# Expert numbers for the TensorE loop packed eight to a word in the slot table, loaded once per loop round and unpacked with shifts

A Trainium2 kernel in raw Bass, reviewed for correctness before it was run.

## The reference

~~~python
import numpy as np
import jax
import jax.numpy as jnp
def _softmax(x, axis=-1):
    return jax.nn.softmax(x, axis=axis)
def _gelu(x):
    return jax.nn.gelu(x, approximate=True)
def _silu(x):
    return jax.nn.silu(x)
def _sigmoid(x):
    return jax.nn.sigmoid(x)
def _layernorm(x, axis=-1, eps=1e-05):
    m = jnp.mean(x, axis=axis, keepdims=True)
    v = jnp.var(x, axis=axis, keepdims=True)
    return (x - m) / jnp.sqrt(v + eps)
def _scatter_add(tgt, idx, src, axis=0):
    return tgt.at[idx].add(src)
def _segment_sum(src, seg, n):
    return jax.ops.segment_sum(src, seg, n)
kernel_name = 'mk_vit_tower_d1_tok_img512_r4_301ed6'
def setup_inputs(seed: int=0):
    np.random.seed(seed)
    _w = jnp.asarray
    def _rec_inputs():
        import jax
        import jax.numpy as jnp
        _rk = jax.random.key(seed)
        x = -0.000190493 + 0.999948 * jax.random.normal(jax.random.fold_in(_rk, 1), (128, 2, 104, 104), jnp.float32)
        return x
    x = _rec_inputs()
    def _L0_tok_setup():
        import jax, jax.numpy as jnp
        import numpy as np
        HP = 4
        PATCH = 8
        EPS = 1e-07
        def _shifts(x):
            h, w = (x.shape[2], x.shape[3])
            pad2 = ((0, 0), (0, 0))
            left_up = jnp.pad(x[:, :, HP:, :w - HP], pad2 + ((0, HP), (HP, 0)))
            right_up = jnp.pad(x[:, :, HP:, HP:], pad2 + ((0, HP), (0, HP)))
            left_down = jnp.pad(x[:, :, :h - HP, :w - HP], pad2 + ((HP, 0), (HP, 0)))
            right_down = jnp.pad(x[:, :, :h - HP, HP:], pad2 + ((HP, 0), (0, HP)))
            return (left_up, right_up, left_down, right_down)
        key = jax.random.key(seed)
        k1, k2, k3, k4 = jax.random.split(key, 4)
        B, C, S = (128, 2, 104)
        embed_dim = 128
        x = jax.random.normal(k1, (B, C, S, S), dtype=jnp.float32)
        gamma = 1.0 + 0.05 * jax.random.normal(k2, (10, S, S), dtype=jnp.float32)
        beta = 0.05 * jax.random.normal(k3, (10, S, S), dtype=jnp.float32)
        W = 0.02 * jax.random.normal(k4, (embed_dim, 10, PATCH, PATCH), dtype=jnp.float32)
        b = jnp.zeros((embed_dim,), dtype=jnp.float32)
        return {'x': x, 'gamma': gamma, 'beta': beta, 'W': W, 'b': b}
    _L0_tok_all = _L0_tok_setup()
    _L0_tok_in = {k: v for k, v in _L0_tok_all.items() if k in ('gamma', 'beta', 'W', 'b')}
    del _L0_tok_all
    def _L0_attn_setup():
        import jax, jax.numpy as jnp
        import numpy as np
        B, S, D_IN, UNITS = (8, 512, 128, 128)
        def _glorot(key, fan_in, fan_out):
            limit = np.sqrt(6.0 / (fan_in + fan_out)).astype(np.float32)
            return jax.random.uniform(key, (fan_in, fan_out), jnp.float32, -limit, limit)
        key = jax.random.key(seed)
        kq, kwq, kwv, kwk = jax.random.split(key, 4)
        return {'query': jax.random.normal(kq, (B, S, D_IN), jnp.float32), 'Wq': _glorot(kwq, D_IN, UNITS), 'Wv': _glorot(kwv, D_IN, UNITS), 'Wk': _glorot(kwk, D_IN, UNITS)}
    _L0_attn_all = _L0_attn_setup()
    _L0_attn_in = {k: v for k, v in _L0_attn_all.items() if k in ('Wq', 'Wv', 'Wk')}
    del _L0_attn_all
    def _L0_ffn_setup():
        import jax, jax.numpy as jnp
        import numpy as np
        B, S, D, F, E = (4, 512, 128, 512, 8)
        key = jax.random.key(seed)
        k = jax.random.split(key, 5)
        x = jax.random.normal(k[0], (B, S, D), dtype=jnp.float32)
        Ws = jax.random.normal(k[1], (D, E), dtype=jnp.float32) * 0.02
        bs = jnp.zeros((E,), dtype=jnp.float32)
        W1 = jax.random.normal(k[2], (E, D, F), dtype=jnp.float32) * 0.02
        b1 = jnp.zeros((E, F), dtype=jnp.float32)
        W2 = jax.random.normal(k[3], (E, F, D), dtype=jnp.float32) * 0.02
        b2 = jnp.zeros((E, D), dtype=jnp.float32)
        return {'x': x, 'Ws': Ws, 'bs': bs, 'W1': W1, 'b1': b1, 'W2': W2, 'b2': b2}
    _L0_ffn_all = _L0_ffn_setup()
    _L0_ffn_in = {k: v for k, v in _L0_ffn_all.items() if k in ('Ws', 'bs', 'W1', 'b1', 'W2', 'b2')}
    del _L0_ffn_all
    return {'x': x, 'L0_tok_gamma': _L0_tok_in['gamma'], 'L0_tok_beta': _L0_tok_in['beta'], 'L0_tok_W': _L0_tok_in['W'], 'L0_tok_b': _L0_tok_in['b'], 'L0_attn_Wq': _L0_attn_in['Wq'], 'L0_attn_Wv': _L0_attn_in['Wv'], 'L0_attn_Wk': _L0_attn_in['Wk'], 'L0_ffn_Ws': _L0_ffn_in['Ws'], 'L0_ffn_bs': _L0_ffn_in['bs'], 'L0_ffn_W1': _L0_ffn_in['W1'], 'L0_ffn_b1': _L0_ffn_in['b1'], 'L0_ffn_W2': _L0_ffn_in['W2'], 'L0_ffn_b2': _L0_ffn_in['b2']}
def reference(x, L0_tok_gamma, L0_tok_beta, L0_tok_W, L0_tok_b, L0_attn_Wq, L0_attn_Wv, L0_attn_Wk, L0_ffn_Ws, L0_ffn_bs, L0_ffn_W1, L0_ffn_b1, L0_ffn_W2, L0_ffn_b2):
    import jax
    import jax.numpy as jnp
    def _L0_tok_ref(x, gamma, beta, W, b):
        import jax, jax.numpy as jnp
        import numpy as np
        HP = 4
        PATCH = 8
        EPS = 1e-07
        def _shifts(x):
            h, w = (x.shape[2], x.shape[3])
            pad2 = ((0, 0), (0, 0))
            left_up = jnp.pad(x[:, :, HP:, :w - HP], pad2 + ((0, HP), (HP, 0)))
            right_up = jnp.pad(x[:, :, HP:, HP:], pad2 + ((0, HP), (0, HP)))
            left_down = jnp.pad(x[:, :, :h - HP, :w - HP], pad2 + ((HP, 0), (HP, 0)))
            right_down = jnp.pad(x[:, :, :h - HP, HP:], pad2 + ((HP, 0), (0, HP)))
            return (left_up, right_up, left_down, right_down)
        lu, ru, ld, rd = _shifts(x)
        concat = jnp.concatenate((x, lu, ru, ld, rd), axis=1)
        mean = jnp.mean(concat, axis=(1, 2, 3), keepdims=True)
        var = jnp.var(concat, axis=(1, 2, 3), keepdims=True)
        normed = (concat - mean) * jax.lax.rsqrt(var + EPS)
        normed = normed * gamma[None] + beta[None]
        y = jax.lax.conv_general_dilated(normed, W, window_strides=(PATCH, PATCH), padding='VALID', dimension_numbers=('NCHW', 'OIHW', 'NCHW'))
        y = y + b[None, :, None, None]
        B, E = (y.shape[0], y.shape[1])
        y = y.reshape(B, E, -1).transpose(0, 2, 1)
        return y
    def _L0_attn_ref(query, Wq, Wv, Wk):
        import jax, jax.numpy as jnp
        import numpy as np
        B, S, D_IN, UNITS = (8, 512, 128, 128)
        def _glorot(key, fan_in, fan_out):
            limit = np.sqrt(6.0 / (fan_in + fan_out)).astype(np.float32)
            return jax.random.uniform(key, (fan_in, fan_out), jnp.float32, -limit, limit)
        q = jax.nn.sigmoid(jnp.einsum('bsd,du->bsu', query, Wq))
        k = jax.nn.sigmoid(jnp.einsum('bsd,du->bsu', query, Wv))
        v = jax.nn.sigmoid(jnp.einsum('bsd,du->bsu', query, Wk))
        d_in = query.shape[-1]
        score = jnp.einsum('bqu,bku->bqk', q, k) / jnp.sqrt(jnp.float32(d_in))
        s = score.shape[1]
        masked = jnp.where(jnp.triu(jnp.ones((s, s), bool)), -jnp.inf, score)
        rest = jax.nn.softmax(masked[:, 1:, :], axis=-1)
        attn = jnp.concatenate([jnp.zeros((score.shape[0], 1, s), score.dtype), rest], axis=1)
        return jnp.einsum('bqk,bku->bqu', attn, v)
    def _L0_ffn_ref(x, Ws, bs, W1, b1, W2, b2):
        import jax, jax.numpy as jnp
        import numpy as np
        B, S, D, F, E = (4, 512, 128, 512, 8)
        Bb, Ss, Dd = x.shape
        xt = x.reshape(-1, Dd)
        logits = xt @ Ws + bs
        probs = jax.nn.softmax(logits, axis=-1)
        prob_max = jnp.max(probs, axis=-1)
        routes = jnp.argmax(probs, axis=-1)
        onehot = jax.nn.one_hot(routes, W1.shape[0], dtype=xt.dtype)
        def expert_ffn(w1, bb1, w2, bb2):
            h = jax.nn.gelu(xt @ w1 + bb1, approximate=False)
            return h @ w2 + bb2
        y = jax.vmap(expert_ffn)(W1, b1, W2, b2)
        out = jnp.einsum('te,etd->td', onehot, y)
        out = out * prob_max[:, None]
        return out.reshape(Bb, Ss, Dd)
    h = _L0_tok_ref(x, L0_tok_gamma, L0_tok_beta, L0_tok_W, L0_tok_b)
    h = h + _L0_attn_ref(_layernorm(h, axis=-1), L0_attn_Wq, L0_attn_Wv, L0_attn_Wk)
    h = h + _L0_ffn_ref(_layernorm(h, axis=-1), L0_ffn_Ws, L0_ffn_bs, L0_ffn_W1, L0_ffn_b1, L0_ffn_W2, L0_ffn_b2)
    return h
_drawn_inputs = setup_inputs
def setup_inputs(seed=0):
    import zlib
    import numpy as np
    out = dict(_drawn_inputs(seed))
    spreads = {'L0_tok_b': (0.0, 0.1),
     'L0_ffn_bs': (0.0, 0.439),
     'L0_ffn_b1': (0.0, 0.8),
     'L0_ffn_b2': (0.0, 0.336)}
    factors = {'L0_attn_Wq': 8.0, 'L0_attn_Wv': 8.0, 'L0_ffn_W1': 4.314, 'L0_ffn_W2': 3.905}
    for name, (base, spread) in spreads.items():
        noise = np.random.default_rng([zlib.crc32(name.encode()), seed]).standard_normal(out[name].shape)
        drawn = base * np.exp(spread * noise) if base else spread * noise
        out[name] = jnp.asarray(drawn.astype(out[name].dtype))
    for name, factor in factors.items():
        out[name] = (out[name] * factor).astype(out[name].dtype)
    return out
~~~

## The kernel before

This version passed the check below.

Parts that the change does not touch are left out, as marked.

~~~python
from contextlib import ExitStack
import numpy as np
import concourse.bass as bass
from concourse import mybir
F32 = mybir.dt.float32
BF16 = mybir.dt.bfloat16
F16 = mybir.dt.float16
I32 = mybir.dt.int32
ALU = mybir.AluOpType
ACT = mybir.ActivationFunctionType
AX = mybir.AxisListType
IMAGES = 128
D = 128
GRID = 13
TOKENS = GRID * GRID
ALL = IMAGES * TOKENS
VARIANTS = 5
PIXELS = 10 * 104 * 104
TOK_EPS = 1e-7
LN_EPS = 1e-5
GROUP_AT = [0, 4, 7, 10]
GROUP_N = [4, 3, 3, 3]
GROUPS = len(GROUP_AT)
ROW_UNROLL = 4
PARTS = 12
CHUNKS = [(0, 3), (3, 6), (6, 9), (9, 12), (12, 13)]
RUNS = [(0, 0, 1), (0, 1, 3), (1, 3, 6), (2, 6, 9), (3, 9, 12), (4, 12, 13)]
PE_CHUNK = 3
PAIRS = IMAGES // 2
HEAD = 105
TAIL = TOKENS - HEAD
PAIR = 2 * TOKENS
EXPERTS = 8
F = 512
FC = F // 128
SLOT = 256
REGION = ALL + SLOT
DUMMY = EXPERTS * REGION
SLOTS = (ALL + EXPERTS * (SLOT - 1)) // SLOT
PAY = D + 4
NOBODY = 1 << 20
SLOT_UNROLL = 8
OUT_RING = 4
W_SCALE = 64.0
MASKED = -30000.0
SCORE_SCALE = 0.25 / float(np.sqrt(np.float32(D)))
C_ID, C_UP, C_TRI, C_TRIT, C_MULT = 0, 128, 256, 384, 448
C_DESC, C_RUN0, C_ID0, C_HALF, C_SLOT = 457, 465, 473, 476, 478
C_END = C_SLOT + SLOTS
def constants():
    c = np.zeros((128, C_END), np.float32)
    k = np.arange(128)
    c[:, C_ID:C_ID + 128] = np.eye(128)
    c[:, C_UP:C_UP + 128] = k[:, None] < k[None, :]
    c[:, C_TRI:C_TRI + 128] = np.where(k[:, None] < k[None, :], 0.0, MASKED)
    c[:, C_TRIT:C_TRIT + 64] = np.where(k[:, None] % 64 < k[None, :64], 0.0, MASKED)
    r, s = k // 64, k // 32 % 2
    for a in range(3):
        for b in range(3):
            over = 2 - ((a == 0) & (r == 0)) - ((a == 2) & (r == 1))
            across = 2 - ((b == 0) & (s == 0)) - ((b == 2) & (s == 1))
            c[:, C_MULT + 3 * a + b] = 1 + over * across
    e = np.arange(EXPERTS)
    c[:, C_DESC:C_DESC + EXPERTS] = EXPERTS - e
    c[:, C_RUN0:C_RUN0 + EXPERTS] = e * REGION
    c[:, C_ID0] = k
    c[:, C_ID0 + 1] = TOKENS + k
    c[:, C_ID0 + 2] = np.where(k < TAIL, HEAD + k, TOKENS + HEAD + k - TAIL)
    c[:, C_HALF] = np.where(k == 0, 0.0, 0.5)
    c[:, C_HALF + 1] = 0.5
    c[:, C_SLOT:C_END] = np.arange(SLOTS)
    return c
def own_wait(eng, sem, value, passed):
    if not isinstance(value, int):
        value = eng.to_reg(value)
    eng.wait_ge(passed, 1)
    eng.wait_ge(sem, value)
class Kept:
    def __init__(self, nc):
        def sb(name, shape, dt=F32):
            return nc.alloc_sbuf_tensor(name, shape, dt)
        def dram(name, shape, dt=F32):
            return nc.dram_tensor(name, shape, dt, kind="Internal").ap()
        self.banks = [nc.alloc_psum_tensor(f"bank{i}", [128, 512], F32) for i in range(8)]
# ... lines 85 to 96 left out
    def col(self, at, n=1):
        return self.const[:, at:at + n]
class TokenizerRows:
    def __init__(self, nc, ctx, kept, a):
        self.xa = ctx.enter_context(nc.sbuf_tensor("x_aligned", [128, 2, GRID * IMAGES], F32))
        self.xo = ctx.enter_context(nc.sbuf_tensor("x_offset", [128, 4, (GRID + 1) * IMAGES], F32))
        self.gbr = ctx.enter_context(nc.sbuf_tensor("parts_row", [PARTS, 2, GRID * D], BF16))
        self.s_xa = [nc.alloc_semaphore(f"x_aligned_loaded{i}") for i in range(2)]
        self.s_xo = [nc.alloc_semaphore(f"x_offset_loaded{i}") for i in range(4)]
        self.s_gb = [nc.alloc_semaphore(f"parts_row_loaded{i}") for i in range(2)]
        self.xa_d = a["x_al"].rearrange("p r c b -> p (r c b)")
        self.xo_d = a["x_off"].rearrange("p r c b -> p (r c b)")
        self.gb_d = kept.gb
    def load_xa(self, eng, row, n):
        w = GRID * IMAGES
        eng.dma_start(self.xa[:, n % 2, :], self.xa_d[:, bass.ds(row * w, w)]).then_inc(self.s_xa[n % 2], 16)
    def load_parts(self, eng, row, n):
        w = GRID * D
        eng.dma_start(self.gbr[:, n % 2, :], self.gb_d[:, bass.ds(row * w, w)]).then_inc(self.s_gb[n % 2], 16)
    def load_xo(self, eng, row, n):
        w = (GRID + 1) * IMAGES
        eng.dma_start(self.xo[:, n % 4, :], self.xo_d[:, bass.ds(row * w, w)]).then_inc(self.s_xo[n % 4], 16)
def image_statistics(nc, kept, hnT, tok, rows_in, a):
    with ExitStack() as ctx:
        def sb(name, shape, dt=F32):
            return ctx.enter_context(nc.sbuf_tensor("stats_" + name, shape, dt))
        def sem(name):
            return nc.alloc_semaphore("stats_" + name)
        ROW = GRID * IMAGES
# ... lines 126 to 128 left out
        X_RUNS = [run for run in RUNS if run[0] < PE_CHUNK]
# ... lines 130 to 152 left out
        T_AT, T_N = [0, 128], [128, TOKENS - 128]
        def squares(c):
            lo, hi = CHUNKS[c]
            return sq[:, c % 2, 0:(hi - lo) * ROW].rearrange("p (r c b) -> p r c b", c=GRID, b=IMAGES)
        with nc.Block() as block:
            @block.sync
            def _(sp_):
# ... lines 160 to 203 left out
            def _(dve):
# ... lines 205 to 207 left out
                dve.wait_ge(s_b, 16)
                steps = 0
                def link(ins):
                    nonlocal steps
                    steps += 1
                    ins.then_inc(s_ch, 1)
                    dve.wait_ge(s_ch, steps)
                for j in range(2):
                    n = T_N[j]
                    ps = gb_ps[0:n, 256 * j:256 * j + 256].rearrange("p (q e) -> p q e", q=2)
                    r = [t[0:n, j, :, :] for t in (rest, rest2, rest3)]
                    nc.vector.tensor_copy(r[0][:, 0, :], ps[:, 0, :])
                    link(nc.vector.scalar_tensor_tensor(out=r[0][:, 1, :], in0=ps[:, 1, :],
                                                        scalar=kept.const[0:n, C_HALF + j:C_HALF + j + 1],
                                                        in1=b_tok[0:n, :], op0=ALU.add, op1=ALU.add))
                    link(nc.vector.tensor_copy(part[0:n, j, :, 0, :], r[0]))
                    link(nc.vector.tensor_tensor(r[1], r[0], part[0:n, j, :, 0, :], ALU.subtract))
                    link(nc.vector.tensor_copy(part[0:n, j, :, 1, :], r[1]))
                    link(nc.vector.tensor_tensor(r[2], r[1], part[0:n, j, :, 1, :], ALU.subtract))
                    link(nc.vector.tensor_copy(part[0:n, j, :, 2, :], r[2]))
                def reduce_x(chunk):
                    for n, (c, first, end) in enumerate(X_RUNS):
                        if c == chunk:
                            dve.wait_ge(s_x[c], 16)
                            nc.vector.tensor_reduce(red[:, n, :], x[:, first:end, 1:GRID - 1, :]
                                                    .rearrange("p r c b -> p b r c"), AX.XY, ALU.add)\
                                .then_inc(s_xred, 1)
                def reduce_squares(chunk):
                    for n, (c, first, end) in enumerate(RUNS):
                        if c == chunk:
                            dve.wait_ge(s_sq, c + 1)
                            at = CHUNKS[c][0]
                            nc.vector.tensor_reduce(red[:, len(X_RUNS) + n, :],
                                                    squares(c)[:, first - at:end - at, 1:GRID - 1, :]
                                                    .rearrange("p r c b -> p b r c"), AX.XY, ALU.add)\
                                .then_inc(s_sqred, 1)
                for c in range(len(CHUNKS)):
# ... lines 245 to 329 left out
def tokenizer(nc, kept, hnT, tok, rows_in):
    with ExitStack() as ctx:
        def sb(name, shape, dt=F32):
            return ctx.enter_context(nc.sbuf_tensor("tok_" + name, shape, dt))
        def sem(name):
            return nc.alloc_semaphore("tok_" + name)
# ... lines 336 to 352 left out
        RD = GRID * D
        def rows(eng, row):
            row(0, 0)
            with eng.Fori(0, (GRID - 1) // ROW_UNROLL) as i:
                for j in range(1, ROW_UNROLL + 1):
                    row(i, j)
        def lagged(i, j, g, lag):
            n = GROUPS * j + g - lag
            return None if n < 0 else (i, n // GROUPS, n % GROUPS)
        def drained(step, lag):
            i, j = (GRID - 1) // ROW_UNROLL - 1, ROW_UNROLL
            for n in range(lag):
                step(*lagged(i, j + 1, n, lag))
        def weights_free(eng, i, j, pj):
            before = GRID if pj == GRID - 1 else 4 if pj < 3 else 3
            if GRID * j + pj - before >= 0:
                eng.wait_ge(s_tok, GRID * (ROW_UNROLL * i + j) + pj - before + 1)
        def slot(pj):
            return 3 if pj == GRID - 1 else pj % 3
# ... lines 372 to 539 left out
def attention(nc, kept, hnT, ffn, a):
    with ExitStack() as ctx:
        def sb(name, shape, dt=F32):
            return ctx.enter_context(nc.sbuf_tensor("attn_" + name, shape, dt))
        def sem(name):
            return nc.alloc_semaphore("attn_" + name)
        RING = 4
# ... lines 547 to 575 left out
        N = [HEAD, HEAD, 128]
# ... lines 577 to 587 left out
        INITS = 19
        CHOICE, PLACE = 6, 5
        LAST = 5
        PEEL, UNROLL = 7, RING
        LOOPS = (PAIRS - PEEL) // UNROLL
        W_PARTS = FC
        W1_STEP, W2_STEP = 2, PAIRS - UNROLL * LOOPS
        def w_part(j, live):
            for w, first, here in ((0, W1_STEP, True), (1, W2_STEP, not live(0))):
                if here and first <= j < first + W_PARTS:
                    c, n = j - first, EXPERTS * D
                    hi, lo = (ffn[name][c][:, :] for name in (("w2_hi", "w2_lo") if w else ("w1_hi", "w1_lo")))
                    return w_ffn[:, c * n:(c + 1) * n], hi, lo, W_PARTS * w + c + 1
        def steps(eng, step):
            for n in range(PEEL):
                step(0, n, lambda lag, n=n: n >= lag)
# ... lines 604 to 608 left out
        with nc.Block() as block:
            @block.sync
            def _(sp):
                def load(i, j):
# ... lines 613 to 618 left out
                    for k in range(2):
                        sp.dma_start(hin[TAIL * k:TAIL * (k + 1), j % 2, 2, :], h[bass.ds(2 * p + k, 1), HEAD * D:]
                                     .rearrange("b (t e) -> (b t) e", e=D)).then_inc(s_hin[j % 2], 16)
                def step(i, j, live):
                    if live(0):
                        load(i, j)
# ... lines 625 to 633 left out
            def _(pool):
                pool.wait_ge(s_init, INITS)
                last_row = pool.to_reg(DUMMY - 1)
                def rstd(i, j):
# ... lines 638 to 640 left out
                    if j >= 1:
                        pool.wait_ge(s_rs, p)
                    nc.gpsimd.tensor_tensor(ve[:, :], o[:, :, D + 1], eps[:, :], ALU.add).then_inc(s_pool, 1)
                    if j >= RING:
                        number = o[:, :, D + 3].bitcast(I32)
# ... lines 646 to 648 left out
                def scatter(i, j):
                    p = RING * i + j
                    own_wait(pool, s_placed, p + 1, s_init)
                    for k in range(3):
                        n = N[k]
                        nc.gpsimd.indirect_dma_start(
# ... lines 655 to 657 left out
                            bounds_check=last_row, oob_is_err=False).then_inc(s_sc[j % RING], 16)
                def step(i, j, live):
                    if live(3):
                        rstd(i, j - 3)
# ... lines 662 to 667 left out
            def _(act):
# ... lines 669 to 715 left out
                def exp_logits(i, j):
                    p = RING * i + j
                    act.wait_ge(s_choice, CHOICE * p + 3)
                    nc.scalar.activation(ex[:, j % 2, :, :], d[:, :, :], ACT.Exp).then_inc(s_ex, 1)
                def step(i, j, live):
                    if live(4):
                        copy_xT(i, j - 4)
# ... lines 723 to 739 left out
            def _(dve):
# ... lines 741 to 790 left out
                def shifts(i, j):
# ... lines 792 to 796 left out
                    nc.vector.scalar_tensor_tensor(out=shift[:, :], in0=o[:, :, D], scalar=-1.0, in1=o[:, :, D + 1],
                                                   op0=ALU.mult, op1=ALU.mult).then_inc(s_shift, 1)
                def over_tiles(t):
                    return t[:, :].unsqueeze(1).broadcast_to([128, 3, EXPERTS])
                def over_experts(t):
                    return t[:, :].unsqueeze(2).broadcast_to([128, 3, EXPERTS])
                def place(i, j):
                    p = RING * i + j
# ... lines 805 to 808 left out
                    if j >= 1:
                        dve.wait_ge(s_placed, p)
                    nc.vector.tensor_tensor(rr[:, :, :], rk, over_tiles(run), ALU.add).then_inc(s_place, 1)
                    dve.wait_ge(s_ex, p + 1)
                    nc.vector.tensor_reduce(se[:, 0, :], ex[:, j % 2, :, :], AX.X, ALU.add).then_inc(s_place, 1)
                    dve.wait_ge(s_place, done + 1)
                    nc.vector.tensor_tensor(rro[:, :, :], rr[:, :, :], oh[:, j % 2, :, :], ALU.mult)\
                        .then_inc(s_place, 1)
                    dve.wait_ge(s_place, done + 2)
                    nc.vector.tensor_scalar(se[:, 1, :], se[:, 0, :], W_SCALE, None, ALU.mult).then_inc(s_place, 1)
                    dve.wait_ge(s_place, done + 3)
                    nc.vector.tensor_reduce(pos[:, :], rro[:, :, :], AX.X, ALU.add).then_inc(s_place, 1)
                    nc.vector.tensor_tensor(run_next[:, :], run[:, :], rk_ps[:, 24:32], ALU.add)
                    dve.wait_ge(s_place, done + 4)
                    nc.vector.reciprocal(pay[:, j % RING, :, D + 2], se[:, 1, :])
                    dve.wait_ge(s_place, done + 5)
                    nc.vector.tensor_copy(idx[:, j % RING, :], pos[:, :]).then_inc(s_placed, 1)
                def step(i, j, live):
                    choosing, attended = live(4), live(2)
                    c, b = j - 4, j - 2
# ... lines 829 to 836 left out
                    if choosing:
                        dve.wait_ge(s_lg, RING * i + c + 1)
                        nc.vector.tensor_tensor(lb[:, :, :], lg, over_tiles(kept.b_s), ALU.add).then_inc(s_choice, 1)
                        dve.wait_ge(s_choice, chosen + 1)
                        nc.vector.tensor_reduce(m[:, :], lb[:, :, :], AX.X, ALU.max).then_inc(s_choice, 1)
# ... lines 842 to 849 left out
                    if attended:
                        dve.wait_ge(s_ops, RING * i + b + 1)
                        nc.vector.tensor_scalar(den[:, 0, :], o[:, :, D], 1e-30, None, ALU.max).then_inc(s_den, 1)
                    if choosing:
                        dve.wait_ge(s_choice, chosen + 3)
                        nc.vector.scalar_tensor_tensor(out=w[:, :, :], in0=d[:, :, :], scalar=0.0, in1=desc,
                                                       op0=ALU.is_equal, op1=ALU.mult).then_inc(s_choice, 1)
                    if attended:
                        dve.wait_ge(s_den, den_steps + 1)
# ... lines 859 to 862 left out
                    if attended:
# ... lines 864 to 867 left out
                        for k in range(3):
                            last = nc.vector.scalar_tensor_tensor(
                                out=pay[0:N[k], b % RING, k, 0:D], in0=o[0:N[k], k, 0:D],
                                scalar=den[0:N[k], 1, k:k + 1], in1=hin[0:N[k], b % 2, k, :],
                                op0=ALU.mult, op1=ALU.add)
                        last.then_inc(s_h2, 1)
                    if choosing:
# ... lines 875 to 885 left out
                    if j < 3:
                        split_b2(j)
                    if (part := w_part(j, live)) is not None:
                        whole, hi, lo, parts = part
                        dve.wait_ge(s_w_hi, parts)
                        nc.vector.scalar_tensor_tensor(out=lo, in0=whole, scalar=W_SCALE, in1=hi, op0=ALU.mult,
                                                       op1=ALU.subtract).then_inc(s_w_lo, 1)
                steps(dve, step)
            @block.tensor
            def _(pe):
# ... lines 896 to 968 left out
                def ranks(i, j):
# ... lines 970 to 982 left out
                    last.then_inc(s_rk, 1)
                def step(i, j, live):
                    if live(1):
                        queries_keys(i, j - 1)
                    if live(4):
                        logits(i, j - 4)
                    if live(2):
                        attend(i, j - 2)
                    if live(1):
                        values(i, j - 1)
                        scores(i, j - 1)
                    if live(3):
                        transposes(i, j - 3)
                    if live(4):
                        ranks(i, j - 4)
                steps(pe, step)
def plan(nc, kept, table):
    with ExitStack() as ctx:
        def sb(name, shape, dt=F32):
            return ctx.enter_context(nc.sbuf_tensor("plan_" + name, shape, dt))
        def sem(name):
            return nc.alloc_semaphore("plan_" + name)
        run_i = sb("run_i", [1, EXPERTS], I32)
        n_i = sb("slots_i", [1, 2, EXPERTS], I32)
        f = sb("expert_rows", [1, 8, EXPERTS])
        le = sb("expert_order", [1, EXPERTS, EXPERTS])
        nle = sb("slots_before", [1, EXPERTS, EXPERTS])
        ge = sb("slot_past_expert", [1, SLOTS, EXPERTS])
        gd = sb("slot_jumps", [1, SLOTS, EXPERTS])
        sl = sb("slot_rows", [1, 6, SLOTS])
        pad = sb("padding", [128, 2, PAY])
        s_pad, s_p, s_fill = sem("padding_set"), sem("plan_step"), sem("padding_stored")
        with nc.Block() as block:
            @block.sync
            def _(sp):
                sp.wait_ge(s_pad, 2)
                rows = kept.by_expert
                sp.dma_start(rows[DUMMY:DUMMY + SLOT, :].rearrange("(p k) c -> p k c", k=2), pad[:, :, :])\
                    .then_inc(s_fill, 16)
                sp.wait_ge(s_p, 1)
                for x in range(EXPERTS):
                    at = sp.value_load(run_i[0:1, x:x + 1], min_val=0, max_val=DUMMY - SLOT)
                    sp.dma_start(rows[bass.ds(at, SLOT), :].rearrange("(p k) c -> p k c", k=2), pad[:, :, :])\
                        .then_inc(s_fill, 16)
                sp.wait_ge(s_fill, 16 * (EXPERTS + 1))
            @block.vector
            def _(dve):
                nc.vector.memset(pad[:, :, 0:D + 3], 0.0).then_inc(s_pad, 1)
                nc.vector.memset(pad[:, :, D + 3:PAY].bitcast(I32), NOBODY).then_inc(s_pad, 1)
                count = 0
                def link(ins):
                    nonlocal count
                    count += 1
                    ins.then_inc(s_p, 1)
                    dve.wait_ge(s_p, count)
                run = kept.run[PAIRS % 2][0:1, :]
                c = kept.const
                link(nc.vector.tensor_copy(run_i[:, :], run))
                link(nc.vector.tensor_tensor(f[:, 0, :], run, c[0:1, C_RUN0:C_RUN0 + EXPERTS], ALU.subtract))
                link(nc.vector.tensor_scalar(f[:, 1, :], f[:, 0, :], float(SLOT - 1), None, ALU.add))
                link(nc.vector.tensor_copy(n_i[:, 0, :], f[:, 1, :]))
                link(nc.vector.tensor_scalar(n_i[:, 1, :], n_i[:, 0, :], int(np.log2(SLOT)), None,
                                             ALU.arith_shift_right))
                link(nc.vector.tensor_copy(f[:, 2, :], n_i[:, 1, :]))
                desc = c[0:1, C_DESC:C_DESC + EXPERTS]
                sq = [1, EXPERTS, EXPERTS]
                link(nc.vector.tensor_tensor(le[:, :, :], desc.unsqueeze(1).broadcast_to(sq),
                                             desc.unsqueeze(2).broadcast_to(sq), ALU.is_ge))
                link(nc.vector.tensor_tensor(nle[:, :, :], le[:, :, :], f[:, 2, :].unsqueeze(1).broadcast_to(sq),
                                             ALU.mult))
                link(nc.vector.tensor_reduce(f[:, 3, :], nle[:, :, :], AX.X, ALU.add))
                link(nc.vector.tensor_scalar(f[:, 4, :], f[:, 2, :], -float(SLOT), float(REGION), ALU.mult, ALU.add))
                se = [1, SLOTS, EXPERTS]
                s = c[0:1, C_SLOT:C_SLOT + SLOTS]
                link(nc.vector.tensor_tensor(ge[:, :, :], f[:, 3, :].unsqueeze(1).broadcast_to(se),
                                             s.unsqueeze(2).broadcast_to(se), ALU.is_le))
                link(nc.vector.tensor_reduce(sl[:, 0, :], ge[:, :, :], AX.X, ALU.add))
                link(nc.vector.tensor_scalar(sl[:, 1, :], sl[:, 0, :], float(EXPERTS - 1), None, ALU.min))
                link(nc.vector.tensor_copy(table[:, 0, :], sl[:, 1, :]))
                link(nc.vector.tensor_tensor(gd[:, :, :], ge[:, :, :], f[:, 4, :].unsqueeze(1).broadcast_to(se),
                                             ALU.mult))
                link(nc.vector.tensor_reduce(sl[:, 2, :], gd[:, :, :], AX.X, ALU.add))
                link(nc.vector.scalar_tensor_tensor(out=sl[:, 3, :], in0=s, scalar=float(SLOT), in1=sl[:, 2, :],
                                                    op0=ALU.mult, op1=ALU.add))
                link(nc.vector.tensor_scalar(sl[:, 4, :], sl[:, 3, :], float(DUMMY), None, ALU.min))
                link(nc.vector.tensor_copy(table[:, 1, :], sl[:, 4, :]))
def experts(nc, kept, table, ffn, out):
    with ExitStack() as ctx:
        def sb(name, shape, dt=F32):
            return ctx.enter_context(nc.sbuf_tensor("ffn_" + name, shape, dt))
        def sem(name):
            return nc.alloc_semaphore("ffn_" + name)
        pay = sb("rows", [128, SLOT_UNROLL, 2, PAY])
        xn = sb("x_n", [128, 2, 2, D])
        xh = sb("x_hi", [128, 2, SLOT], F16)
        xl = sb("x_lo", [128, 2, SLOT], F16)
        g = sb("gelu", [128, 2, FC, SLOT])
        HALVES = 4
        gh = sb("gelu_hi", [128, HALVES, FC, SLOT], F16)
        gl = sb("gelu_lo", [128, HALVES, FC, SLOT], F16)
        o = sb("out_rows", [128, OUT_RING, 2, D])
        up_ps = [kept.banks[0:2], kept.banks[2:4]]
        down_ps, t_ps = kept.banks[4:6], kept.banks[6:8]
        s_in = [sem(f"rows_loaded{i}") for i in range(SLOT_UNROLL)]
        s_xn, s_t, s_hi, s_lo = sem("x_n"), sem("x_t_ps"), sem("x_hi"), sem("x_lo")
        s_up, s_g, s_ghi, s_glo = sem("up_ps"), sem("gelu"), sem("gelu_hi"), sem("gelu_lo")
        s_down, s_o = sem("down_ps"), sem("out_rows")
        s_st = [sem(f"stored{i}") for i in range(OUT_RING)]
        LAST = 5
        PEEL = OUT_RING + LAST
        LOOPS = (SLOTS - PEEL) // SLOT_UNROLL
        def steps(eng, step):
            for n in range(PEEL):
                step(0, n, lambda lag, n=n: n >= lag)
            with eng.Fori(0, LOOPS) as i:
                for j in range(PEEL, PEEL + SLOT_UNROLL):
                    step(i, j, lambda lag: True)
            for n in range(PEEL + SLOT_UNROLL * LOOPS, SLOTS + LAST):
                step(LOOPS, n - SLOT_UNROLL * LOOPS, lambda lag, n=n: n - lag < SLOTS)
        def stores(i, j):
            return SLOT_UNROLL // OUT_RING * i + j // OUT_RING + 1
        def expert(eng, s):
            return eng.value_load(table[0:1, 0, bass.ds(s, 1)], min_val=0, max_val=EXPERTS - 1)
        with nc.Block() as block:
            @block.sync
            def _(sp):
                def load(i, j):
                    s = SLOT_UNROLL * i + j
                    at = sp.value_load(table[0:1, 1, bass.ds(s, 1)], min_val=0, max_val=DUMMY)
                    if j >= SLOT_UNROLL:
                        sp.wait_ge(s_st[j % OUT_RING], 32 * stores(i, j - SLOT_UNROLL))
                    sp.dma_start(pay[:, j % SLOT_UNROLL, :, :], kept.by_expert[bass.ds(at, SLOT), :]
                                 .rearrange("(k p) c -> p k c", k=2)).then_inc(s_in[j % SLOT_UNROLL], 16)
                for j in range(SLOT_UNROLL):
                    load(0, j)
                with sp.Fori(0, SLOTS // SLOT_UNROLL - 1) as i:
                    for j in range(SLOT_UNROLL, 2 * SLOT_UNROLL):
                        load(i, j)
                for j in range(SLOT_UNROLL, SLOT_UNROLL + SLOTS % SLOT_UNROLL):
                    load(SLOTS // SLOT_UNROLL - 1, j)
            @block.gpsimd
            def _(pool):
                last_row = pool.to_reg(ALL - 1)
                def store(i, j):
                    s = SLOT_UNROLL * i + j
                    own_wait(pool, s_o, s + 1, s_xn)
                    for k in range(2):
                        nc.gpsimd.indirect_dma_start(
                            out=out[:, :], out_offset=bass.IndirectOffsetOnAxis(
                                ap=pay[:, j % SLOT_UNROLL, k, D + 3:D + 4].bitcast(I32), axis=0),
                            in_=o[:, j % OUT_RING, k, :], in_offset=None,
                            bounds_check=last_row, oob_is_err=False).then_inc(s_st[j % OUT_RING], 16)
                steps(pool, lambda i, j, live: live(5) and store(i, j - 5))
                for s in range(SLOTS - OUT_RING, SLOTS):
                    pool.wait_ge(s_st[s % OUT_RING], 32 * stores(0, s))
            @block.scalar
            def _(act):
# ... lines 1140 to 1146 left out
                def gelu(i, j):
                    s = SLOT_UNROLL * i + j
                    x = expert(act, s)
                    if j >= 2:
                        act.wait_ge(s_glo, s - 1)
                    for c in range(FC):
                        if c % 2 == 0:
                            act.wait_ge(s_up, 2 * s + c // 2 + 1)
                        last = nc.scalar.activation(g[:, j % 2, c, :],
                                                    up_ps[j % 2][c // 2][:, c % 2 * SLOT:(c % 2 + 1) * SLOT],
                                                    ACT.Gelu, bias=kept.b1[:, bass.ds(x * FC + c, 1)],
                                                    scale=1.0 / W_SCALE)
                    last.then_inc(s_g, 1)
                def gelu_high(i, j):
# ... lines 1161 to 1164 left out
                    nc.scalar.activation(gh[:, j % HALVES, :, :], g[:, j % 2, :, :], ACT.Copy).then_inc(s_ghi, 1)
                def step(i, j, live):
                    if live(3):
                        gelu_high(i, j - 3)
                    if live(1):
                        high(i, j - 1)
                    if live(2):
                        gelu(i, j - 2)
                steps(act, step)
            @block.vector
            def _(dve):
                def normalise(i, j):
# ... lines 1177 to 1181 left out
                    for k in range(2):
                        last = nc.vector.tensor_scalar(xn[:, j % 2, k, :], p[:, k, 0:D], p[:, k, D:D + 1],
                                                       p[:, k, D + 1:D + 2], ALU.subtract, ALU.mult)
                    last.then_inc(s_xn, 1)
                def low(i, j):
# ... lines 1187 to 1200 left out
                def finish(i, j):
# ... lines 1202 to 1206 left out
                    for k in range(2):
                        last = nc.vector.scalar_tensor_tensor(out=o[:, j % OUT_RING, k, :], in0=down_ps[j % 2][:, k * D:(k + 1) * D],
                                                              scalar=p[:, k, D + 2:D + 3], in1=p[:, k, 0:D],
                                                              op0=ALU.mult, op1=ALU.add)
                    last.then_inc(s_o, 1)
                def step(i, j, live):
                    if live(5):
                        finish(i, j - 5)
# ... lines 1215 to 1218 left out
                    if live(0):
                        normalise(i, j)
                steps(dve, step)
            @block.tensor
            def _(pe):
                def transposes(i, j):
# ... lines 1225 to 1231 left out
                    last.then_inc(s_t, 1)
                def up(i, j, x):
                    s = SLOT_UNROLL * i + j
                    pe.wait_ge(s_lo, s + 1)
                    if j >= 2:
                        pe.wait_ge(s_g, s - 1)
                    for c in range(FC):
                        u = up_ps[j % 2][c // 2][:, c % 2 * SLOT:(c % 2 + 1) * SLOT]
                        hi, lo = (ffn[n][c][:, bass.ds(x * D, D)] for n in ("w1_hi", "w1_lo"))
                        nc.tensor.matmul(u, hi, xh[:, j % 2, :], start=True, stop=False)
                        nc.tensor.matmul(u, hi, xl[:, j % 2, :], start=False, stop=False)
                        last = nc.tensor.matmul(u, lo, xh[:, j % 2, :], start=False, stop=True)
                        if c % 2 == 1:
                            last.then_inc(s_up, 1)
                def down(i, j, x):
                    s = SLOT_UNROLL * i + j
                    pe.wait_ge(s_glo, s + 1)
                    if j >= 2:
                        pe.wait_ge(s_o, s - 1)
                    o = down_ps[j % 2][:, 0:2 * D].rearrange("p (k e) -> p k e", k=2)
                    nc.tensor.matmul(o, kept.share[:, :], kept.b2[:, bass.ds(x * D, D)].unsqueeze(1)
                                     .broadcast_to([96, 2, D]), start=True, stop=False)
                    for k in range(2):
                        for c in range(FC):
                            ghi, glo = (t[:, j % HALVES, c, k * 128:(k + 1) * 128] for t in (gh, gl))
                            whi, wlo = (ffn[n][c][:, bass.ds(x * D, D)] for n in ("w2_hi", "w2_lo"))
                            nc.tensor.matmul(o[:, k, :], ghi, whi, start=False, stop=False)
                            nc.tensor.matmul(o[:, k, :], ghi, wlo, start=False, stop=False)
                            last = nc.tensor.matmul(o[:, k, :], glo, whi, start=False,
                                                    stop=k == 1 and c == FC - 1)
                    last.then_inc(s_down, 1)
                def step(i, j, live):
                    if live(2):
                        x_up = expert(pe, SLOT_UNROLL * i + j - 2)
                    if live(5):
                        down(i, j - 5, expert(pe, SLOT_UNROLL * i + j - 5))
                    if live(1):
                        transposes(i, j - 1)
                    if live(2):
                        up(i, j - 2, x_up)
                steps(pe, step)
def build(nc, out, **a):
    kept = Kept(nc)
    with nc.sbuf_tensor("hnT", [128, ALL], F32) as hnT:
        with ExitStack() as ctx:
            def sb(name, shape, dt=F32):
                return ctx.enter_context(nc.sbuf_tensor(name, shape, dt))
            tok = {"w": sb("w_tok_sb", [128, VARIANTS, D]), "gamma": sb("gamma_sb", [128, TOKENS, VARIANTS]),
                   "rstd": sb("rstd_image", [128, 1]), "stT": sb("image_parts_T", [PARTS, IMAGES], BF16)}
            rows_in = TokenizerRows(nc, ctx, kept, a)
            image_statistics(nc, kept, hnT, tok, rows_in, a)
            tokenizer(nc, kept, hnT, tok, rows_in)
        with nc.sbuf_tensor("slot_table", [1, 2, SLOTS], I32) as table, ExitStack() as ctx:
            ffn = {n: [ctx.enter_context(nc.sbuf_tensor(f"{n}{c}", [128, EXPERTS * D], F16)) for c in range(FC)]
                   for n in ("w1_hi", "w1_lo", "w2_hi", "w2_lo")}
            attention(nc, kept, hnT, ffn, a)
            plan(nc, kept, table)
            experts(nc, kept, table, ffn, out)
def kernel(x, L0_tok_gamma, L0_tok_beta, L0_tok_W, L0_tok_b, L0_attn_Wq, L0_attn_Wv, L0_attn_Wk,
           L0_ffn_Ws, L0_ffn_bs, L0_ffn_W1, L0_ffn_b1, L0_ffn_W2, L0_ffn_b2):
    import concourse.bacc as bacc
    from concourse.bass_utils import run_bass_kernel_spmd
    def patches(p, g):
        b = p.shape[0]
        return np.asarray(p).reshape(b, 2, g, 2, 4, g, 2, 4).transpose(3, 6, 1, 4, 7, 2, 5, 0).reshape(128, g, g, b)
    def positions(p):
        return np.asarray(p).reshape(VARIANTS, 2, GRID, 2, 4, GRID, 2, 4).transpose(3, 6, 1, 4, 7, 2, 5, 0)\
            .reshape(128, TOKENS, VARIANTS)
    x = np.asarray(x)
    arrays = {
        "x_al": patches(x, GRID),
        "x_off": patches(np.pad(x, ((0, 0), (0, 0), (4, 4), (4, 4))), GRID + 1),
        "gamma": positions(L0_tok_gamma),
        "beta": positions(L0_tok_beta),
        "w_tok": np.asarray(L0_tok_W).reshape(D, VARIANTS, 2, 2, 4, 2, 4).transpose(3, 5, 2, 4, 6, 1, 0)
        .reshape(128, VARIANTS, D),
        "b_tok": np.asarray(L0_tok_b).reshape(1, D),
# ... lines 1309 to 1319 left out
    aps = {n: nc.dram_tensor(n, v.shape, F32, kind="ExternalInput").ap() for n, v in arrays.items()}
    out = nc.dram_tensor("out", (ALL, D), F32, kind="ExternalOutput").ap()
    build(nc, out, **aps)
    r = run_bass_kernel_spmd(nc, [arrays], core_ids=[0])
    return r.results[0]["out"].reshape(IMAGES, TOKENS, D)
~~~

## The change

The expert phase's TensorE stream read the slot table from SBUF twice per slot to learn which expert's weights to use. The change has `plan` build a third table row whose word `s` holds the expert numbers of slots `s` to `s + 7` as base-8 digits, made by three doubling steps on VectorE. Each loop round of TensorE then loads two words, one for the up projection and one for the down projection, and takes each step's expert with a shift and a mask. Peeled and trailing steps keep the direct load.

~~~diff
--- before.py
+++ after.py
@@ -39,8 +39,9 @@
 SLOTS = (ALL + EXPERTS * (SLOT - 1)) // SLOT
 PAY = D + 4
 NOBODY = 1 << 20
 SLOT_UNROLL = 8
+WORDS = SLOTS - SLOT_UNROLL + 1
 OUT_RING = 4
 W_SCALE = 64.0
 MASKED = -30000.0
 SCORE_SCALE = 0.25 / float(np.sqrt(np.float32(D)))
@@ -1008,9 +1009,9 @@
         le = sb("expert_order", [1, EXPERTS, EXPERTS])
         nle = sb("slots_before", [1, EXPERTS, EXPERTS])
         ge = sb("slot_past_expert", [1, SLOTS, EXPERTS])
         gd = sb("slot_jumps", [1, SLOTS, EXPERTS])
-        sl = sb("slot_rows", [1, 6, SLOTS])
+        sl = sb("slot_rows", [1, 7, SLOTS])
         pad = sb("padding", [128, 2, PAY])
         s_pad, s_p, s_fill = sem("padding_set"), sem("plan_step"), sem("padding_stored")
         with nc.Block() as block:
             @block.sync
@@ -1058,8 +1059,13 @@
                                              s.unsqueeze(2).broadcast_to(se), ALU.is_le))
                 link(nc.vector.tensor_reduce(sl[:, 0, :], ge[:, :, :], AX.X, ALU.add))
                 link(nc.vector.tensor_scalar(sl[:, 1, :], sl[:, 0, :], float(EXPERTS - 1), None, ALU.min))
                 link(nc.vector.tensor_copy(table[:, 0, :], sl[:, 1, :]))
+                for n, (to, of) in ((1, (5, 1)), (2, (6, 5)), (4, (5, 6))):
+                    link(nc.vector.scalar_tensor_tensor(out=sl[:, to, 0:SLOTS - n], in0=sl[:, of, n:SLOTS],
+                                                        scalar=float(EXPERTS ** n), in1=sl[:, of, 0:SLOTS - n],
+                                                        op0=ALU.mult, op1=ALU.add))
+                link(nc.vector.tensor_copy(table[:, 2, 0:WORDS], sl[:, 5, 0:WORDS]))
                 link(nc.vector.tensor_tensor(gd[:, :, :], ge[:, :, :], f[:, 4, :].unsqueeze(1).broadcast_to(se),
                                              ALU.mult))
                 link(nc.vector.tensor_reduce(sl[:, 2, :], gd[:, :, :], AX.X, ALU.add))
                 link(nc.vector.scalar_tensor_tensor(out=sl[:, 3, :], in0=s, scalar=float(SLOT), in1=sl[:, 2, :],
@@ -1090,12 +1096,13 @@
         s_st = [sem(f"stored{i}") for i in range(OUT_RING)]
         LAST = 5
         PEEL = OUT_RING + LAST
         LOOPS = (SLOTS - PEEL) // SLOT_UNROLL
-        def steps(eng, step):
+        def steps(eng, step, round_begins=lambda i: None):
             for n in range(PEEL):
                 step(0, n, lambda lag, n=n: n >= lag)
             with eng.Fori(0, LOOPS) as i:
+                round_begins(i)
                 for j in range(PEEL, PEEL + SLOT_UNROLL):
                     step(i, j, lambda lag: True)
             for n in range(PEEL + SLOT_UNROLL * LOOPS, SLOTS + LAST):
                 step(LOOPS, n - SLOT_UNROLL * LOOPS, lambda lag, n=n: n - lag < SLOTS)
@@ -1259,18 +1266,25 @@
                             nc.tensor.matmul(o[:, k, :], ghi, wlo, start=False, stop=False)
                             last = nc.tensor.matmul(o[:, k, :], glo, whi, start=False,
                                                     stop=k == 1 and c == FC - 1)
                     last.then_inc(s_down, 1)
+                words = {}
+                def load_words(i):
+                    for lag in (2, 5):
+                        words[lag] = pe.value_load(table[0:1, 2, bass.ds(SLOT_UNROLL * i + PEEL - lag, 1)], min_val=0,
+                                                   max_val=EXPERTS ** SLOT_UNROLL - 1)
+                def expert_of(i, j, lag):
+                    if isinstance(i, int):
+                        return expert(pe, SLOT_UNROLL * i + j - lag)
+                    return (words[lag] >> 3 * (j - PEEL)) & (EXPERTS - 1)
                 def step(i, j, live):
-                    if live(2):
-                        x_up = expert(pe, SLOT_UNROLL * i + j - 2)
                     if live(5):
-                        down(i, j - 5, expert(pe, SLOT_UNROLL * i + j - 5))
+                        down(i, j - 5, expert_of(i, j, 5))
                     if live(1):
                         transposes(i, j - 1)
                     if live(2):
-                        up(i, j - 2, x_up)
-                steps(pe, step)
+                        up(i, j - 2, expert_of(i, j, 2))
+                steps(pe, step, load_words)
 def build(nc, out, **a):
     kept = Kept(nc)
     with nc.sbuf_tensor("hnT", [128, ALL], F32) as hnT:
         with ExitStack() as ctx:
@@ -1280,9 +1294,9 @@
                    "rstd": sb("rstd_image", [128, 1]), "stT": sb("image_parts_T", [PARTS, IMAGES], BF16)}
             rows_in = TokenizerRows(nc, ctx, kept, a)
             image_statistics(nc, kept, hnT, tok, rows_in, a)
             tokenizer(nc, kept, hnT, tok, rows_in)
-        with nc.sbuf_tensor("slot_table", [1, 2, SLOTS], I32) as table, ExitStack() as ctx:
+        with nc.sbuf_tensor("slot_table", [1, 3, SLOTS], I32) as table, ExitStack() as ctx:
             ffn = {n: [ctx.enter_context(nc.sbuf_tensor(f"{n}{c}", [128, EXPERTS * D], F16)) for c in range(FC)]
                    for n in ("w1_hi", "w1_lo", "w2_hi", "w2_lo")}
             attention(nc, kept, hnT, ffn, a)
             plan(nc, kept, table)
~~~

## The check

The check is the build for the chip, then a run in the instruction-level simulator with its race detector on. The run must end, and the outputs must be finite and agree with the reference within bounds. The ways it can end:

A. it passes
B. a data race: two accesses to the same memory (SBUF, PSUM or DRAM) that nothing orders, a PSUM bank conflict among them
C. a semaphore race: a wait that different increments can meet, or an increment or clear that is not ordered with a wait and can change what the wait sees
D. deadlock or hang: instructions wait on each other for ever, whether the build finds the cycle, the simulator stops, or the run times out
E. NaN or inf turns up in an output or on the way
F. wrong values: finite, but they differ from the reference by more than the check allows
G. a read of memory that was never written or still holds another tile's data, or an access out of bounds
H. the build refuses the kernel: no space, an operand or instruction that the hardware rules do not allow, or a check of the builder such as low-precision accumulation
I. the chip stops the program with an error

## The review, before the run

**Sizes.** `SLOTS` = (21632 + 8·255)//256 = 92, `PEEL` = 9, `LOOPS` = 83//8 = 10 and `WORDS` = 85.

**Loop indexing.** `load_words` reads word 8i + 9 − lag. Step j needs slot 8i + j − lag, which is digit j − 9, and `3 * (j - PEEL)` runs from 0 to 21. With i at most 9 the highest word read is 79, below 85. It covers slots up to 86. Peeled and tail steps pass an integer `i` and use `expert`, still under the same `live` guards. Safe.

**Numerics.** The digits are 0 to 7. The doubling steps reach 63, then 4095, then 16777215 = 2^24 − 1. The largest intermediate product is 4095·4096 = 16773120. The Trainium skill's "VectorE: DVE Perf Modes" says integers are exact in the fp32 datapath below 2^24, so the copy to I32 is exact. `max_val=EXPERTS ** SLOT_UNROLL - 1` matches.

**Ordering in `plan`.** Every new instruction goes through `link`, which increments `s_p` and waits for the new count. Row 5 is overwritten by the third step only after the second has read it. No step writes the row it reads. The sync engine only needs `s_p` ≥ 1, for `run_i`, and that instruction is still first. The table is read in the next `nc.Block`, as before. No race.

**TensorE stream.** `down`, `transposes` and `up` keep their order, waits and PSUM banks. Only the source of `x` differs. The two word values are reloaded at the top of each round.

**Builder.** `bass.ds(x * D, D)` now takes a shifted and masked expression. The builder must accept `>>` and `&` and bound the result by 7. Nothing shown proves that it does, so a small risk remains.

**Initialised reads in the doubling steps: the least trusted place.** The three steps share the slices `out=sl[:, to, 0:SLOTS - n]` and `in0=sl[:, of, n:SLOTS]`.

- n = 1 reads row 1, which is fully written, and writes row 5 at 0..90. Element 91 of row 5 is never written.
- n = 2 reads row 5 at 2..91. Element 91 is unwritten, so row 6 element 89 is garbage. The step writes row 6 at 0..89 only.
- n = 4 reads row 6 at 4..91. Element 89 is garbage, and 90 and 91 are unwritten. Row 5 elements 85, 86 and 87 become garbage.

The final copy takes `sl[:, 5, 0:WORDS]`, elements 0..84, which depend only on real digits. The delivered words are therefore right, and a wrong-value failure is unlikely.

The reads themselves remain. No memset covers `sl`, and no other instruction writes rows 5 and 6. If stack allocation follows source order, `sl` starts about 40 KB after `hnT`. The tokenizer's `xo` ring filled that area earlier, and attention's buffers probably did later. The bytes would then hold finite old data rather than fresh NaN, but they belong to a tensor that has been released. A simulator that refuses bytes still owned by an earlier tile stops at the n = 2 step, before the expert phase starts. If raw SBUF tensors escape that check, the garbage is dropped and the run passes. If the bytes count as unwritten and the read is not refused, NaN appears on the way.

Shrinking the outputs to 91, 89 and 85 elements, with matching inputs, would remove every such read.

Chances: A 0.32, B 0.01, C 0.01, D 0.01, E 0.07, F 0.02, G 0.48, H 0.07, I 0.01.

Forecast: G

## The result

The version read memory that it had not written, or went out of bounds.

~~~text
RuntimeError: Attempt to read data for sbuf tensor plan_slot_rows (id: 105) accessed memory that's potentially conflicting with
  - attn_tanh_qk (line 544, 
~~~

## The repair

A later version passed the same check. Against the failing version:

~~~diff
--- before.py
+++ after.py
@@ -1055,20 +1055,21 @@
                 link(nc.vector.tensor_scalar(f[:, 4, :], f[:, 2, :], -float(SLOT), float(REGION), ALU.mult, ALU.add))
                 se = [1, SLOTS, EXPERTS]
                 s = c[0:1, C_SLOT:C_SLOT + SLOTS]
                 link(nc.vector.tensor_tensor(ge[:, :, :], f[:, 3, :].unsqueeze(1).broadcast_to(se),
                                              s.unsqueeze(2).broadcast_to(se), ALU.is_le))
                 link(nc.vector.tensor_reduce(sl[:, 0, :], ge[:, :, :], AX.X, ALU.add))
                 link(nc.vector.tensor_scalar(sl[:, 1, :], sl[:, 0, :], float(EXPERTS - 1), None, ALU.min))
                 link(nc.vector.tensor_copy(table[:, 0, :], sl[:, 1, :]))
                 for n, (to, of) in ((1, (5, 1)), (2, (6, 5)), (4, (5, 6))):
-                    link(nc.vector.scalar_tensor_tensor(out=sl[:, to, 0:SLOTS - n], in0=sl[:, of, n:SLOTS],
-                                                        scalar=float(EXPERTS ** n), in1=sl[:, of, 0:SLOTS - n],
+                    width = SLOTS + 1 - 2 * n
+                    link(nc.vector.scalar_tensor_tensor(out=sl[:, to, 0:width], in0=sl[:, of, n:n + width],
+                                                        scalar=float(EXPERTS ** n), in1=sl[:, of, 0:width],
                                                         op0=ALU.mult, op1=ALU.add))
                 link(nc.vector.tensor_copy(table[:, 2, 0:WORDS], sl[:, 5, 0:WORDS]))
                 link(nc.vector.tensor_tensor(gd[:, :, :], ge[:, :, :], f[:, 4, :].unsqueeze(1).broadcast_to(se),
                                              ALU.mult))
                 link(nc.vector.tensor_reduce(sl[:, 2, :], gd[:, :, :], AX.X, ALU.add))
                 link(nc.vector.scalar_tensor_tensor(out=sl[:, 3, :], in0=s, scalar=float(SLOT), in1=sl[:, 2, :],
                                                     op0=ALU.mult, op1=ALU.add))
                 link(nc.vector.tensor_scalar(sl[:, 4, :], sl[:, 3, :], float(DUMMY), None, ALU.min))
                 link(nc.vector.tensor_copy(table[:, 1, :], sl[:, 4, :]))
~~~

## Why

**The lines.** The three doubling steps use one pair of slices, `out=sl[:, to, 0:SLOTS - n]` and `in0=sl[:, of, n:SLOTS]`. The input always runs to the end of its row. The output always stops `n` short of the end. Each step feeds the next, so from the second step on the input reaches past what was written.

**The arithmetic.** `SLOTS` is (21632 + 2040) // 256 = 92, so a row has elements 0 to 91.

- n = 1 reads row 1, which is fully written by the `ALU.min` step. It writes row 5 at 0 to 90.
- n = 2 reads row 5 at 2 to 91. Nothing has written element 91. It writes row 6 at 0 to 89, and element 89 is built from that unwritten value.
- n = 4 reads row 6 at 4 to 91. Elements 90 and 91 are unwritten and 89 is garbage. It writes row 5 at 0 to 87, where 85, 86 and 87 are garbage.

No memset covers `sl`, and no other instruction writes rows 5 or 6. Every earlier read of `sl` in `plan` is of row 0 or row 1, and both are whole. The n = 2 step is therefore the first instruction that reads unwritten bytes of this tensor.

**The message.** It names `plan_slot_rows`, which is `sl`, and says that the read touched memory "potentially conflicting with" `attn_tanh_qk`. That name carries the `attn_` prefix of the buffers in `attention`, which are released when its `ExitStack` closes, before `plan` opens its own. `plan_slot_rows` was placed over some of the same bytes. Element 91 of row 5 still belonged to the earlier tensor because the new one had never written it. This is why the report is an ownership refusal.

**The repair.** The line `width = SLOTS + 1 - 2 * n`, with `0:width` on the output and on `in1` and `n:n + width` on `in0`, removes the fault. After step n a word covers 2n slots, so 92 − 2n + 1 start positions are valid.

- n = 1: width 91, the same accesses as before.
- n = 2: width 89. It reads row 5 up to element 90, the last one written.
- n = 4: width 85. It reads row 6 up to element 88, the last one written, and writes exactly `WORDS` = 85 elements.

Every element read has now been written in the same chain, so the cause is gone and the check is not merely quieted. A memset of `sl` would only have given the unused tail a defined value.

The scale `float(EXPERTS ** n)`, the final copy, the extra table row, `load_words` and `expert_of` are unchanged in the version that passed. The shift and mask on a loaded word, and the 2^24 − 1 limit, had no part in the failure.

**Not settled.** The message is cut off and, as printed, names neither the reading instruction nor the byte. The n = 2 step follows from the code. The allocations in `attention` are left out, so the exact overlay with `attn_tanh_qk` cannot be recomputed. Whether the n = 4 step would have been refused on its own was not run.

## On a chip

By the code, only the checker objects: the stale values reach row 6 element 89 and row 5 elements 85 to 87, while `table[:, 2, 0:WORDS]` takes elements 0 to 84, and apart from the doubling steps and that copy nothing reads rows 5 and 6. This rests on the code alone; the failing version was not run on a chip.

## The review in hindsight

The review named the cause and chose the right letter. The deciding step was to write out written and read ranges for each of the three steps instead of judging the shared slice once: "n = 2 reads row 5 at 2..91. Element 91 is unwritten". It then kept two questions apart. The delivered words are right, because the copy stops at element 84, yet the read itself still happens. That closed off wrong values without closing off a refused read.

Its reasoning on placement, that the bytes would hold old data of a released tensor and that "attention's buffers probably did later" fill them, agrees with the tool naming `attn_tanh_qk`. The widths it proposed, 91, 89 and 85, are those of the repair. The small risk it left on the builder accepting `>>` and `&` is answered by the later version, which passed with those lines unchanged.

## What to carry to other kernels

When a chain of shifted-window steps shares one slice formula, write down for each step the range written and the range the next step reads. A window that shortens the output by `n` must also bound the next input by what was written, not by the row length. A correct final slice does not excuse the reads before it: the simulator refuses a VectorE read of unwritten bytes that an earlier buffer owned, even if the result is later dropped.
